# A change to a kernel

A Trainium2 kernel in raw Bass for eight cores. Each change is traced through the code before it is run; then its result is given, and at the end why.

## The inputs

From the reference program:

~~~python
kernel_name = 'mk_seq_preln_d1_jaxref_1024_0b9fb0'
def setup_inputs(seed: int = 0):
    np.random.seed(seed)
    _w = jnp.asarray
    def _L0_attn_setup():
        import jax, jax.numpy as jnp
        import numpy as np
        D_MODEL = 1024
        NUM_HEADS = 16
        HEAD_DIM = D_MODEL // NUM_HEADS
        BATCH = 4
        SEQ = 2048
        def circulant(x, c, b):
            d = c.shape[0]
            y = jnp.fft.irfft(jnp.fft.rfft(x, axis=-1) * jnp.fft.rfft(c), n=d, axis=-1)
            return y + b
        key = jax.random.key(seed)
        ks = jax.random.split(key, 9)
        scale = 1.0 / np.sqrt(D_MODEL)
        inp = {'x': jax.random.normal(ks[0], (BATCH, SEQ, D_MODEL), dtype=jnp.float32), 'wq_c': jax.random.normal(ks[1], (D_MODEL,), dtype=jnp.float32) * scale, 'wq_b': jnp.zeros((D_MODEL,), dtype=jnp.float32), 'wk_c': jax.random.normal(ks[2], (D_MODEL,), dtype=jnp.float32) * scale, 'wk_b': jnp.zeros((D_MODEL,), dtype=jnp.float32), 'wv_c': jax.random.normal(ks[3], (D_MODEL,), dtype=jnp.float32) * scale, 'wv_b': jnp.zeros((D_MODEL,), dtype=jnp.float32), 'wo_c': jax.random.normal(ks[4], (D_MODEL,), dtype=jnp.float32) * scale, 'wo_b': jnp.zeros((D_MODEL,), dtype=jnp.float32)}
        return inp
    _L0_attn_in = _L0_attn_setup()
    def _L0_ffn_setup():
        import jax, jax.numpy as jnp
        import numpy as np
        B, S, D = (1, 2048, 1024)
        E, K, F = (8, 2, 1408)
        NS = 2
        SCALE = 2.5
        def _swiglu_mlp(x, wg, wu, wd):
            return jax.nn.silu(x @ wg) * (x @ wu) @ wd
        key = jax.random.key(seed)
        ks = jax.random.split(key, 8)
        s = 0.02
        return {'hidden_states': jax.random.normal(ks[0], (B, S, D), jnp.float32), 'gate_w': jax.random.normal(ks[1], (E, D), jnp.float32) * s, 'w_gate': jax.random.normal(ks[2], (E, D, F), jnp.float32) * s, 'w_up': jax.random.normal(ks[3], (E, D, F), jnp.float32) * s, 'w_down': jax.random.normal(ks[4], (E, F, D), jnp.float32) * s, 'sw_gate': jax.random.normal(ks[5], (D, F * NS), jnp.float32) * s, 'sw_up': jax.random.normal(ks[6], (D, F * NS), jnp.float32) * s, 'sw_down': jax.random.normal(ks[7], (F * NS, D), jnp.float32) * s}
    _L0_ffn_in = _L0_ffn_setup()
    _d = {
        "L0_attn_x": _L0_attn_in["x"],
        "L0_attn_wq_c": _L0_attn_in["wq_c"],
        "L0_attn_wq_b": _L0_attn_in["wq_b"],
        "L0_attn_wk_c": _L0_attn_in["wk_c"],
        "L0_attn_wk_b": _L0_attn_in["wk_b"],
        "L0_attn_wv_c": _L0_attn_in["wv_c"],
        "L0_attn_wv_b": _L0_attn_in["wv_b"],
        "L0_attn_wo_c": _L0_attn_in["wo_c"],
        "L0_attn_wo_b": _L0_attn_in["wo_b"],
        "L0_ffn_gate_w": _L0_ffn_in["gate_w"],
        "L0_ffn_w_gate": _L0_ffn_in["w_gate"],
        "L0_ffn_w_up": _L0_ffn_in["w_up"],
        "L0_ffn_w_down": _L0_ffn_in["w_down"],
        "L0_ffn_sw_gate": _L0_ffn_in["sw_gate"],
        "L0_ffn_sw_up": _L0_ffn_in["sw_up"],
        "L0_ffn_sw_down": _L0_ffn_in["sw_down"],
    }
    _x0 = _d["L0_attn_x"]
    _d["L0_attn_x"] = jax.random.normal(jax.random.fold_in(jax.random.key(seed), 1), (4, 4096, 1024), dtype=_x0.dtype)
    del _x0
    return _d
~~~

## The kernel

This version passes the check below. Parts that the changes do not touch are left out, as marked.

~~~python
import numpy as np
import ml_dtypes
from contextlib import ExitStack
import concourse.bass as bass
import concourse.mybir as mybir
from concourse.bass_utils import run_bass_kernel_spmd
F32 = mybir.dt.float32
BF16 = mybir.dt.bfloat16
U32 = mybir.dt.uint32
I32 = mybir.dt.int32
AF = mybir.ActivationFunctionType
ALU = mybir.AluOpType
AX = mybir.AxisListType
SEQ, OWN, D = 4096, 2048, 1024
NDT = 8
NH, HD, NPAIR = 16, 64, 8
NTF, NTO = 32, 16
NCH = 4
E, F, FS = 8, 1408, 2816
NFT, NFS = 11, 22
EPS = 1e-5
PJOBS = 44
NG = 8
TS = 256
NSUB = TS // 128
NT = (2 * OWN + E * (TS - 1)) // TS
TPE = OWN // TS
TILE = [i // 2 + (i % 2) * ((NT + 1) // 2) for i in range(NT)]
GU_CUT = [(0, 4), (4, 4), (8, 3)]
DN_CUT = [(0, 6), (6, 5)]
NSTEP = NPAIR * NCH
NUNIT = 32 * NSTEP
NPJ = PJOBS * NPAIR
TURN_AT = 6
NXG = 8
DW = D + 32
NSWG = 5
def proj_order():
    for g in range(NG):
        if g < NCH:
            yield g
        yield 4 + g
        yield from range(12 + 4 * g, 16 + 4 * g)
PROJ = list(proj_order())
def fill_jobs():
    for tt in range(4):
        for half in range(2):
            yield "out", tt, half, 8, 4
    yield "stat", 0, 0, 30, 1
    yield "norm", 0, 0, 30, 1
    yield "rows", 0, 0, 60, 1
    for tt in range(4):
        yield "turn", tt, 0, 8, 1
# ... lines 54 to 67 left out
FILL = list(fill_jobs())
BANKED = ("out", "turn", "logit", "rank", "gate", "up", "down")
NFILL = sum(j[0] in BANKED for j in FILL)
FILL_NO = {j[:3]: sum(x[0] in BANKED for x in FILL[:i]) for i, j in enumerate(FILL)}
def fill_value(cc, kind, a=0, b=0):
    return NFILL * cc + FILL_NO[kind, a, b] + 1
def slot_value(cc, kind, a=0, b=0):
    return NPJ + fill_value(cc, kind, a, b)
def paced(costs, units, first, last):
    upto, m, spent, total = [], 0, 0, sum(costs)
    for u in range(units):
        while m < len(costs) and spent < total * (u + 1 - first) / (last - first):
            spent += costs[m]
            m += 1
        upto.append(m)
    return upto
PROJ_UPTO = paced([4 if j < 12 else 1 for j in PROJ for _ in range(8)], 32, 0, 32)
FILL_UPTO = paced([c for _, _, _, n, c in FILL for _ in range(n)], 256, TURN_AT + 2, 250)
assert PROJ_UPTO[-1] == 8 * PJOBS and FILL_UPTO[-1] == sum(j[3] for j in FILL)
def fill_at(u):
    lo, hi = FILL_UPTO[u - 1] if u else 0, FILL_UPTO[u]
    steps, ends, at = [], [], 0
    for i, (_, _, _, n, _) in enumerate(FILL):
        steps += [(i, k) for k in range(n) if lo <= at + k < hi]
        at += n
        if (n and lo < at <= hi) or (not n and lo < at <= hi):
            ends.append(i)
    return steps, ends
FILL_AT = [fill_at(u) for u in range(256)]
FILL_ENDS = [[FILL[i] for i in ends] for _, ends in FILL_AT]
def banks_begun(n, kt):
    c, p = n // NPAIR, n % NPAIR
    if c == 0:
        return min(NPJ, PJOBS * (p + 1) + -(-PROJ_UPTO[kt] // 8))
    at, begun = 0, 0
    for kind, _, _, k, _ in FILL:
        if kind in BANKED and at < FILL_UPTO[32 * p + kt]:
            begun += 1
        at += k
    return NPJ + NFILL * (c - 1) + begun
def build_program():
    nc = bass.Bass("TRN2", target_bir_lowering=False)
    xf = nc.dram_tensor("xf", [SEQ, D], F32, kind="ExternalInput").ap()
    cq = nc.dram_tensor("cq", [D, D], F32, kind="ExternalInput").ap()
    ck = nc.dram_tensor("ck", [D, D], F32, kind="ExternalInput").ap()
    cv = nc.dram_tensor("cv", [D, D], F32, kind="ExternalInput").ap()
    co = nc.dram_tensor("co", [D, D], F32, kind="ExternalInput").ap()
    bT = nc.dram_tensor("bT", [128, 4 * NDT], F32, kind="ExternalInput").ap()
    bo = nc.dram_tensor("bo", [128, D], F32, kind="ExternalInput").ap()
    gwT = nc.dram_tensor("gwT", [D, E], F32, kind="ExternalInput").ap()
    wgu = [nc.dram_tensor(f"wgu{k}", [E * 128, 2 * NDT * n * 128], F32, kind="ExternalInput").ap()
           for k, (f0, n) in enumerate(GU_CUT)]
    wdn = [nc.dram_tensor(f"wdn{k}", [E * 128, n * D], F32, kind="ExternalInput").ap()
           for k, (f0, n) in enumerate(DN_CUT)]
    swgu_f = nc.dram_tensor("swgu", [NFS, 128, 2 * NDT * 128], F32, kind="ExternalInput").ap()
    swdn_f = nc.dram_tensor("swdn", [4, 128, NFS * 256], F32, kind="ExternalInput").ap()
    swgu = nc.dram_tensor("swgub", [NFS, 128, 2 * NDT * 128], BF16, kind="Internal").ap()
    swdn = nc.dram_tensor("swdnb", [4, 128, NFS * 256], BF16, kind="Internal").ap()
    kd = nc.dram_tensor("kd", [NPAIR, 128, SEQ], BF16, kind="Internal").ap()
    vd = nc.dram_tensor("vd", [NPAIR, 128, 32 * 130], BF16, kind="Internal").ap()
    qd = nc.dram_tensor("qd", [NPAIR, 128, OWN], BF16, kind="Internal").ap()
    out = nc.dram_tensor("out", [OWN, D], F32, kind="ExternalOutput").ap()
    xs = nc.dram_tensor("xs", [E * OWN, DW], BF16, kind="Internal").ap()
    xr = xf.rearrange("(t p) d -> t p d", p=128)
    outr = out.rearrange("(t p) d -> t p d", p=128)
    with ExitStack() as ctx:
        En = ctx.enter_context
        def sem(name):
            return En(nc.semaphore(name))
        consts = En(nc.sbuf_tensor("consts", [128, 8], F32))
        C_EPS = consts[:, 0:1]
        C_NHALF = consts[:, 1:2]
        C_EIGHTH = consts[:, 3:4]
        C_M12 = consts[:, 4:5]
        identB = En(nc.sbuf_tensor("identB", [128, 128], BF16))
        before = En(nc.sbuf_tensor("before", [128, 128], BF16))
        onesB = En(nc.sbuf_tensor("onesB", [128, 128], BF16))
        biasT = En(nc.sbuf_tensor("biasT", [128, 4 * NDT], F32))
        gw_sb = En(nc.sbuf_tensor("gw_sb", [128, NDT, E], BF16))
        mv1 = En(nc.sbuf_tensor("mv1", [128, NTF, 2], F32))
        ln1 = En(nc.sbuf_tensor("ln1", [128, NTF], F32))
        rs1 = En(nc.sbuf_tensor("rs1", [128, NTF], F32))
        nm1 = En(nc.sbuf_tensor("nm1", [128, NTF], F32))
        rev8 = En(nc.sbuf_tensor("rev8", [128, E], F32))
        region = En(nc.sbuf_tensor("region", [128, E], F32))
        eidx = En(nc.sbuf_tensor("eidx", [128, E], F32))
        ones8 = En(nc.sbuf_tensor("ones8", [128, E], F32))
        tsk = En(nc.sbuf_tensor("tsk", [128, TPE], F32))
        tidx = En(nc.sbuf_tensor("tidx", [128, NT], F32))
        prow = En(nc.sbuf_tensor("prow", [128, NSUB], F32))
        pint = En(nc.sbuf_tensor("pint", [128, 1], I32))
        sel = [En(nc.sbuf_tensor(f"sel{k}", [128, NTO, E], F32)) for k in range(2)]
        posf = [En(nc.sbuf_tensor(f"posf{k}", [128, NTO], F32)) for k in range(2)]
        wtok = [En(nc.sbuf_tensor(f"wtok{k}", [128, NTO], F32)) for k in range(2)]
        pos_i = En(nc.sbuf_tensor("pos_i", [128, NTO, 2], U32))
        tokf = En(nc.sbuf_tensor("tokf", [128, NTO], F32))
        widx = En(nc.sbuf_tensor("widx", [128, NT], U32))
        xidx = En(nc.sbuf_tensor("xidx", [128, NT, NSUB], U32))
        lg = En(nc.sbuf_tensor("lg", [128, NTO, E], F32))
        rka = En(nc.sbuf_tensor("rka", [128, NTO, E], F32))
        rkb = En(nc.sbuf_tensor("rkb", [128, NTO, E], F32))
        rm = [En(nc.sbuf_tensor(f"rm{k}", [128, NTO], F32)) for k in range(4)]
        ez = lg
        mask = En(nc.sbuf_tensor("mask", [128, NTO, E], BF16))
        cum = En(nc.sbuf_tensor("cum", [128, NTO + 1, E], BF16))
        te = [En(nc.sbuf_tensor(f"te{k}", [128, E], F32)) for k in range(4)]
        tk = En(nc.sbuf_tensor("tk", [128, E, TPE], F32))
        again = En(nc.sbuf_tensor("again", [128, NT], F32))
        onehot = En(nc.sbuf_tensor("onehot", [128, NT, E], F32))
        padf = En(nc.sbuf_tensor("padf", [128, NT, NSUB], F32))
        wrow8 = En(nc.sbuf_tensor("wrow8", [128, 3 * E], F32))
        wrow = En(nc.sbuf_tensor("wrow", [128, 4], F32))
        oidx = En(nc.sbuf_tensor("oidx", [128, NXG], U32))
        ti = [En(nc.sbuf_tensor(f"ti{k}", [128, NT], F32)) for k in range(5)]
        st6 = En(nc.sbuf_tensor("st6", [128, 4, 12], F32))
        mv = En(nc.sbuf_tensor("mv", [128, NTO, 2], F32))
        lnv = En(nc.sbuf_tensor("lnv", [128, NTO], F32))
        rs2 = En(nc.sbuf_tensor("rs2", [128, NTO], F32))
        nm2 = En(nc.sbuf_tensor("nm2", [128, NTO], F32))
        spot = (nc.sbuf_base + 63) // 64 * 64
        def place(name, shape, dt):
            nonlocal spot
            t = nc.alloc_sbuf_tensor_at(name, shape, dt, offset=spot)
            size = 4 if dt == F32 else 2
            for n in shape[1:]:
                size *= n
            spot += size
            return t
        core_at = spot
        QTp = [place(f"QTp{i}", [128, OWN], BF16) for i in range(2)]
        KTp = [place(f"KTp{i}", [128, SEQ], BF16) for i in range(2)]
        Vp = [place(f"Vp{i}", [128, 32, 130], BF16) for i in range(2)]
        PT = place("PT", [128, 4, 1024], BF16)
        outT = [place(f"outT{i}", [128, NPAIR, 512], BF16) for i in range(2)]
        orow = place("orow", [128, 2, 4, 128], BF16)
        rinv = place("rinv", [128, 2, 2, 4], F32)
        core_end = spot
        xnT = place("xnT", [128, NDT, SEQ], BF16)
        cqp = [place(f"cqp{i}", [128, NDT, 128], BF16) for i in range(2)]
        ckp = [place(f"ckp{i}", [128, NDT, 128], BF16) for i in range(2)]
        cvp = [place(f"cvp{i}", [128, NDT, 128], BF16) for i in range(2)]
        xst_at = spot
        xst = place("xst", [128, 12, D], F32)
        xnst = place("xnst", [128, 4, D], BF16)
        assert spot <= 229344, spot
        spot = xst_at
        zero = place("zero", [128, 8 * DW], BF16)
        spot = core_end
        co_sb = place("co_sb", [128, NDT, D], BF16)
        bo_sb = place("bo_sb", [128, D], F32)
# ... lines 218 to 223 left out
        ghs = place("ghs", [128, 2, 512], BF16)
        sst_at = spot
        sst = [place(f"sst{i}", [128, 2, 256], F32) for i in range(4)]
        x1c_at = spot
        x1c = place("x1c", [128, 4, D], F32)
        shared_end = spot
        assert spot <= 229344, spot
        egu, edn = [[], []], [[], []]
        spot = core_at
        for k, (f0, n) in enumerate(GU_CUT):
            egu[0].append(place(f"egu0{k}", [128, 2, NDT, n * 128], BF16))
        for k, (f0, n) in enumerate(DN_CUT):
            edn[0].append(place(f"edn0{k}", [128, n, D], BF16))
        assert spot <= core_end
        spot = core_end
        for k, (f0, n) in enumerate(GU_CUT):
            egu[1].append(place(f"egu1{k}", [128, 2, NDT, n * 128], BF16))
        for k, (f0, n) in enumerate(DN_CUT):
            edn[1].append(place(f"edn1{k}", [128, n, D], BF16))
        xeT = [place(f"xeT{i}", [128, NDT, TS], BF16) for i in range(2)]
        eprod = [place(f"eprod{i}", [128, NFT, TS], BF16) for i in range(2)]
        egs = place("egs", [128, 2, TS], BF16)
        yst = [place(f"yst{i}", [128, D], F32) for i in range(4)]
        xg = [place(f"xg{s}", [128, DW], BF16) for s in range(NXG)]
        assert spot - (NXG - 4) * 2 * DW <= x1c_at and spot <= shared_end, (spot, x1c_at)
        psS = [En(nc.psum_tensor(f"psS{i}", [128, 1024], F32)) for i in range(2)]
        psO = En(nc.psum_tensor("psO", [128, 1024], F32))
        psP = [En(nc.psum_tensor(f"psP{i}", [128, 512], F32)) for i in range(2)]
        psPb = [psP[i][:].bitcast(BF16) for i in range(2)]
        psOv = psO[:].rearrange("p (h x) -> p h x", x=512)[:, :, 0:260].rearrange(
            "p h (q e) -> p h q e", e=65)
        psT = [psS[i // 2][:, 512 * (i % 2):512 * (i % 2) + 512].bitcast(BF16) for i in range(4)]
        psGU = [psS[i // 2][:, 512 * (i % 2):512 * (i % 2) + 512] for i in range(4)]
        psD = [psO[:, 512 * i:512 * i + 512] for i in range(2)]
        set_up = sem("set_up")
        bias_in, gw_in = sem("bias_in"), sem("gw_in")
        xa_in = [sem(f"xa_in{i}") for i in range(3)]
        var1, rs1_ok, nm1_ok, norm1, tr1 = sem("var1"), sem("rs1_ok"), sem("nm1_ok"), sem("norm1"), sem("tr1")
        xnt_v, xnt_s = sem("xnt_v"), sem("xnt_s")
        v_ones, zero_ok = sem("v_ones"), sem("zero_ok")
        wq_in = [sem(f"wq_in{i}") for i in range(2)]
        wk_in = [sem(f"wk_in{i}") for i in range(2)]
        wv_in = [sem(f"wv_in{i}") for i in range(2)]
        proj, fill, slot_ev = sem("proj"), sem("fill"), sem("slot_ev")
# ... lines 268 to 272 left out
        sh_cast = sem("sh_cast")
        co_in, bo_in, x_in, bo_add = sem("co_in"), sem("bo_in"), sem("x_in"), sem("bo_add")
        vstep = sem("vstep")
        var_ok, rs_ok, norm2 = sem("var_ok"), sem("rs_ok"), sem("norm2")
        logit_ok, exp_ok, mask_ok = sem("logit_ok"), sem("exp_ok"), sem("mask_ok")
        pos_ok, w_ok, sc_st, xs_zero = sem("pos_ok"), sem("w_ok"), sem("sc_st"), sem("xs_zero")
        swg_in = [sem(f"swg_in{i}") for i in range(NSWG)]
        swd_in = [sem(f"swd_in{i}") for i in range(2)]
        th_ok = sem("th_ok")
        acc_st = sem("acc_st")
        sst_st = [sem(f"sst_st{i}") for i in range(4)]
        tab_ok, row_ok = sem("tab_ok"), sem("row_ok")
        egu_in = [[sem(f"egu_in{b}{k}") for k in range(len(GU_CUT))] for b in range(2)]
        edn_in = [[sem(f"edn_in{b}{k}") for k in range(len(DN_CUT))] for b in range(2)]
        xg_in = [sem(f"xg_in{s}") for s in range(NXG)]
        xtr, xe_ev = sem("xtr"), sem("xe_ev")
        g_mm, u_mm, g_silu, prod_ev = sem("g_mm"), sem("u_mm"), sem("g_silu"), sem("prod_ev")
        down, y_ev = sem("down"), sem("y_ev")
        y_st = [sem(f"y_st{i}") for i in range(4)]
        NZERO = E * OWN // 1024
        LAST = NCH - 1
        blk = En(nc.Block())
        @blk.gpsimd
        def _(e):
            e.memset(consts[:, 0:1], EPS)
            e.memset(consts[:, 1:2], -0.5)
            e.memset(consts[:, 3:4], 0.125)
            e.memset(consts[:, 4:5], -12.0)
            def load_pair(p):
                cols = slice(128 * p, 128 * (p + 1))
                if p >= 2:
                    e.wait_ge(proj, PJOBS * (p - 1))
                e.dma_start(out=cqp[p % 2][:], in_=cq.rearrange("(t p) n -> p t n", p=128)[:, :, cols]
                            ).then_inc(wq_in[p % 2], 16)
                e.dma_start(out=ckp[p % 2][:], in_=ck.rearrange("(t p) n -> p t n", p=128)[:, :, cols]
                            ).then_inc(wk_in[p % 2], 16)
                e.dma_start(out=cvp[p % 2][:], in_=cv.rearrange("(t p) n -> p t n", p=128)[:, :, cols]
                            ).then_inc(wv_in[p % 2], 16)
# ... lines 311 to 329 left out
            for i in range(TPE):
                e.memset(tsk[:, i:i + 1], float(TS * i))
            for i in range(NT):
                e.memset(tidx[:, i:i + 1], float(TILE[i]))
            for T in range(NTO):
# ... lines 335 to 347 left out
            def add_bo(cc):
                e.wait_ge(x_in, 16 * (cc + 1))
                for tt in range(4):
                    e.tensor_tensor(x1c[:, tt, :], x1c[:, tt, :], bo_sb[:], ALU.add).then_inc(bo_add, 1)
            def scatter(cc):
                e.wait_ge(pos_ok, cc + 1)
                e.wait_ge(w_ok, 2 * cc + 2)
                if cc == 0:
                    e.wait_ge(xs_zero, 16 * NZERO)
                for tt in range(4):
                    for k in range(2):
                        e.indirect_dma_start(
                            out=xs, out_offset=bass.IndirectOffsetOnAxis(ap=pos_i[:, 4 * cc + tt, k:k + 1], axis=0),
                            in_=xn2r[:, tt, :], in_offset=None).then_inc(sc_st, 16)
            e.wait_ge(bo_in, 16)
            add_bo(0)
            for cc in range(LAST):
                scatter(cc)
                add_bo(cc + 1)
                for q in range(4):
                    for pr in range(2):
                        k = 2 * q + pr
                        e.wait_ge(slot_ev, slot_value(cc, "down", q, pr))
                        if k == 0:
                            e.wait_ge(acc_st, 16 * (cc + 1))
                        e.dma_start(out=outr[4 * cc + 2 * pr:4 * cc + 2 * pr + 2, :, 256 * q:256 * q + 256].rearrange("t p d -> p t d"),
                                    in_=sst[k % 4][:], accum_op=ALU.add).then_inc(sst_st[k % 4], 16)
            last_row = e.to_reg(E * 128 - 1)
            def load_expert_gu(i, k):
                f0, n = GU_CUT[k]
                if i >= 2:
                    e.wait_ge(u_mm, NFT * (i - 2) + f0 + n)
                e.indirect_dma_start(
                    out=egu[i % 2][k][:].rearrange("p a t f -> p (a t f)"), out_offset=None, in_=wgu[k],
                    in_offset=bass.IndirectOffsetOnAxis(ap=widx[:, i:i + 1], axis=0),
                    bounds_check=last_row, oob_is_err=False).then_inc(egu_in[i % 2][k], 16)
            def load_expert_dn(i, k):
                if i >= 2:
                    e.wait_ge(down, 2 * NSUB * (i - 1))
                e.indirect_dma_start(
                    out=edn[i % 2][k][:].rearrange("p f d -> p (f d)"), out_offset=None, in_=wdn[k],
                    in_offset=bass.IndirectOffsetOnAxis(ap=widx[:, i:i + 1], axis=0),
                    bounds_check=last_row, oob_is_err=False).then_inc(edn_in[i % 2][k], 16)
            def load_tokens(i):
                for s in range(NSUB):
                    m = NSUB * i + s
                    if m >= NXG:
                        e.wait_ge(xtr, m - NXG + 1)
                        e.wait_ge(row_ok, m - NXG + 1)
                    e.indirect_dma_start(
                        out=xg[m % NXG][:], out_offset=None, in_=xs,
                        in_offset=bass.IndirectOffsetOnAxis(ap=xidx[:, i, s:s + 1], axis=0)).then_inc(xg_in[m % NXG], 16)
            last_token = e.to_reg(OWN - 1)
            def add_rows(i):
                if i == 0:
                    e.wait_ge(acc_st, 16 * NCH)
                    for k in range(4):
                        e.wait_ge(sst_st[k], 16 * 2 * LAST)
                else:
                    for r in range(NSUB * (i - 1), NSUB * i):
                        e.wait_ge(y_st[r % 4], 16 * (r // 4 + 1))
                for r in range(NSUB * i, NSUB * (i + 1)):
                    e.wait_ge(y_ev, 2 * (r + 1))
                    e.indirect_dma_start(
                        out=out, out_offset=bass.IndirectOffsetOnAxis(ap=oidx[:, r % NXG:r % NXG + 1], axis=0),
                        in_=yst[r % 4][:], in_offset=None, bounds_check=last_token, oob_is_err=False,
                        compute_op=ALU.add).then_inc(y_st[r % 4], 16)
            scatter(LAST)
            e.wait_ge(tab_ok, 1)
            e.wait_ge(pv, NUNIT)
            e.wait_ge(fill, fill_value(LAST, "out", 3, 1))
            for k in range(len(GU_CUT)):
                load_expert_gu(0, k)
            for k in range(len(DN_CUT)):
                load_expert_dn(0, k)
            load_expert_gu(1, 0)
            e.wait_ge(tab_ok, 2)
            e.wait_ge(sc_st, 16 * 8 * NCH)
            e.wait_ge(slot_ev, slot_value(LAST, "up", NFS - 1))
            for i in range(4):
                e.wait_ge(sst_st[i], 16 * 2 * LAST)
            load_tokens(0)
            load_tokens(1)
            for k in range(1, len(GU_CUT)):
                load_expert_gu(1, k)
            load_expert_dn(1, 0)
            e.wait_ge(fill, fill_value(LAST, "down", 2, 1))
            load_expert_dn(1, 1)
            e.wait_ge(acc_st, 16 * NCH)
            load_tokens(2)
            load_tokens(3)
            for i in range(2, NT):
                if 4 <= i + 2 < NT:
                    load_tokens(i + 2)
                for k in range(len(GU_CUT)):
                    load_expert_gu(i, k)
                add_rows(i - 2)
                for k in range(len(DN_CUT)):
                    load_expert_dn(i, k)
            add_rows(NT - 2)
            add_rows(NT - 1)
            for i in range(4):
                e.wait_ge(y_st[i], 16 * ((NT * NSUB + 3 - i) // 4))
        @blk.sync
        def _(e):
            for g in range(NG):
                if g >= 3:
                    e.wait_ge(norm1, 4 * (g - 2))
                e.dma_start(out=xst[:, (4 * g) % 12:(4 * g) % 12 + 4, :],
                            in_=xr[4 * g:4 * g + 4].rearrange("t p d -> p t d")).then_inc(xa_in[g % 3], 16)
            for p in range(NPAIR):
                e.wait_ge(slot_ev, PJOBS * (p + 1))
                e.dma_start(out=kd[p], in_=KTp[p % 2][:]).then_inc(kv_st[p % 2], 16)
                e.dma_start(out=vd[p], in_=Vp[p % 2][:].rearrange("p a b -> p (a b)")).then_inc(kv_st[p % 2], 16)
                e.dma_start(out=qd[p], in_=QTp[p % 2][:]).then_inc(kv_st[p % 2], 16)
                if p == 0:
                    e.wait_ge(zero_ok, 1)
                for k in range(2 * p, 2 * p + 2):
                    e.dma_start(out=xs[1024 * k:1024 * (k + 1)].rearrange("(p r) d -> p (r d)", p=128),
                                in_=zero[:]).then_inc(xs_zero, 16)
            def load_kv(n):
                c, p, b = n // NPAIR, n % NPAIR, n % 2
                if c == 1:
                    e.wait_ge(kv_st[b], 48 * 4)
                e.wait_ge(pv, 32 * (n - 1))
                e.dma_start(out=KTp[b][:], in_=kd[p]).then_inc(kv_in[b], 16)
                e.dma_start(out=Vp[b][:].rearrange("p a b -> p (a b)"), in_=vd[p]).then_inc(kv_in[b], 16)
                e.dma_start(out=QTp[b][:, 512 * c:512 * c + 512], in_=qd[p][:, 512 * c:512 * c + 512]
                            ).then_inc(kv_in[b], 16)
            def load_x(cc):
                e.dma_start(out=x1c[:], in_=xr[4 * cc:4 * cc + 4].rearrange("t p d -> p t d")).then_inc(x_in, 16)
            def load_swg(cc, f):
                k = NFS * cc + f
                if k >= NSWG:
                    e.wait_ge(fill, fill_value((k - NSWG) // NFS, "up", (k - NSWG) % NFS))
                e.dma_start(out=swg[k % NSWG][:].rearrange("p a t f -> p (a t f)"), in_=swgu[f]
                            ).then_inc(swg_in[k % NSWG], 16)
            def load_swd(cc, q):
                k = 4 * cc + q
                if k >= 2:
                    e.wait_ge(fill, fill_value((k - 2) // 4, "down", (k - 2) % 4, 1))
                e.dma_start(out=swd[k % 2][:].rearrange("p f d -> p (f d)"), in_=swdn[q]).then_inc(swd_in[k % 2], 16)
            def first_loads(cc):
                for f in range(NSWG):
                    load_swg(cc, f)
                for q in range(2):
                    load_swd(cc, q)
            def after_job(cc, kind, a, b):
                if kind == "rows" and cc < LAST:
                    e.wait_ge(slot_ev, slot_value(cc, "out", 3, 1))
                    e.dma_start(out=outr[4 * cc:4 * cc + 4].rearrange("t p d -> p t d"), in_=x1c[:]).then_inc(acc_st, 16)
                if kind == "wts" and cc < LAST:
                    e.wait_ge(norm2, 4 * (cc + 1))
                    e.wait_ge(acc_st, 16 * (cc + 1))
                    load_x(cc + 1)
                if kind == "up" and a + NSWG < NFS:
                    load_swg(cc, a + NSWG)
                if kind == "down" and b == 1 and a < 2:
                    load_swd(cc, a + 2)
# ... lines 507 to 524 left out
            e.wait_ge(slot_ev, slot_value(LAST, "down", 3, 1))
            e.dma_start(out=outr[4 * LAST:4 * LAST + 4].rearrange("t p d -> p t d"), in_=x1c[:]).then_inc(acc_st, 16)
            e.wait_ge(acc_st, 16 * NCH)
        @blk.tensor
        def _(e):
            free_at = [None, None]
            begun = 0
            def take_bank():
                nonlocal begun
                b = begun % 2
                if free_at[b]:
                    e.wait_ge(*free_at[b])
                begun += 1
                free_at[b] = (slot_ev, begun)
                return b
            e.wait_ge(set_up, 4)
            bank = 0
            def project(p, m):
# ... lines 543 to 553 left out
                if j < 4:
                    ins = e.matmul(pj[:], cqp[b][:, dt, :], xnT[:, dt, j * 512:(j + 1) * 512],
                                   start=(dt == 0), stop=(dt == NDT - 1))
                elif j < 12:
                    kc = j - 4
                    ins = e.matmul(pj[:], ckp[b][:, dt, :], xnT[:, dt, kc * 512:(kc + 1) * 512],
# ... lines 560 to 567 left out
            def project_group(g):
                nonlocal first
                e.wait_ge(xnt_v, 2 * (g + 1))
                e.wait_ge(xnt_s, 2 * (g + 1))
                while first < 8 * PJOBS and PROJ[first // 8] in ((g,) if g < NCH else ()) + (4 + g,) + tuple(
                        range(12 + 4 * g, 16 + 4 * g)):
                    project(0, first)
                    first += 1
# ... lines 576 to 587 left out
            def values(u):
                n, kt = u // 32, u % 32
                e.wait_ge(ex, u + 1)
                if kt == 0 and n >= 1:
                    e.wait_ge(o_rows, n)
                for h in range(2):
                    for qb in range(4):
                        ins = e.matmul(psO[:, 512 * h + 65 * qb:512 * h + 65 * qb + 65],
                                       PT[:, u % 4, 512 * h + 128 * qb:512 * h + 128 * qb + 128],
                                       Vp[n % 2][:, kt, 65 * h:65 * h + 65],
                                       start=(kt == 0 and qb == 0), stop=(kt == 31), skip_group_check=True)
                ins.then_inc(pv, 1)
            def turn_rows(n):
                b = begun % 2
                e.wait_ge(o_rows, n + 1)
                e.wait_ge(*free_at[b])
                for qb in range(4):
                    ins = e.transpose(psPb[b][:, 128 * qb:128 * qb + 128], orow[:, n % 2, qb, :], identB[:])
                ins.then_inc(turned, 1)
                free_at[b] = (turn_ev, n + 1)
            def fill_step(cc, i, k):
# ... lines 609 to 645 left out
                elif kind == "rank":
                    tt = k // 2
                    T = 4 * cc + tt
# ... lines 649 to 702 left out
            def token_tiles(i):
                for s in range(NSUB):
                    m = NSUB * i + s
                    e.wait_ge(xg_in[m % NXG], 16 * (m // NXG + 1))
                    if m >= 2:
                        e.wait_ge(xe_ev, m - 1)
                    else:
                        e.wait_ge(*free_at[m % 2])
                    for dt in range(NDT):
                        ins = e.transpose(psPb[m % 2][:, dt * 128:(dt + 1) * 128],
                                          xg[m % NXG][:, dt * 128:(dt + 1) * 128], identB[:])
                    ins.then_inc(xtr, 1)
            token_tiles(0)
            e.wait_ge(ex, NUNIT)
            for i in range(NT):
                b, lvl = i % 2, 16 * (i // 2 + 1)
                e.wait_ge(xe_ev, NSUB * (i + 1))
                for k, (f0, nf) in enumerate(GU_CUT):
                    e.wait_ge(egu_in[b][k], lvl)
# ... lines 722 to 743 left out
                for s in range(NSUB):
                    for half in range(2):
                        n = 2 * (NSUB * i + s) + half
                        if n >= 2:
                            e.wait_ge(y_ev, n - 1)
                        for f in range(NFT):
                            k = 0 if f < DN_CUT[1][0] else 1
# ... lines 751 to 756 left out
            def columns_out(t):
                e.wait_ge(tr1, t + 1)
                e.activation(xnT[:, :, t * 128:(t + 1) * 128],
                             psT[t % 4].rearrange("p (dt c) -> p dt c", c=128), AF.Copy).then_inc(xnt_s, 1)
# ... lines 761 to 817 left out
        def _(e):
            nstep = 0
            def step(ins):
                nonlocal nstep
                nstep += 1
                ins.then_inc(vstep, 1)
                e.wait_ge(vstep, nstep)
            def wide(ap, like):
                return bass.broadcast_tensor_aps(like, ap)[1]
            taken = 0
            def project_out(p, i):
# ... lines 829 to 840 left out
                if j < 4:
                    e.tensor_scalar(QTp[b][:, j * 512:(j + 1) * 512], pj[:], biasT[:, p:p + 1],
                                    None, ALU.add).then_inc(slot_ev, 1)
                elif j < 12:
                    kc = j - 4
                    e.tensor_scalar(KTp[b][:, kc * 512:(kc + 1) * 512], pj[:],
                                    biasT[:, NDT + p:NDT + p + 1], None, ALU.add).then_inc(slot_ev, 1)
                else:
                    e.tensor_copy(Vp[b][:, j - 12, :].rearrange("p (a b) -> p a b", b=65)[:, :, 0:64],
                                  pj[:, 0:128].rearrange("p (a b) -> p a b", b=64)).then_inc(slot_ev, 1)
                taken += 1
            def group_out(g):
                for t in (4 * g, 4 * g + 2):
                    e.wait_ge(tr1, t + 1)
                    e.tensor_copy(xnT[:, :, t * 128:(t + 1) * 128],
                                  psT[t % 4].rearrange("p (dt c) -> p dt c", c=128)).then_inc(xnt_v, 1)
            def first_pair_out(g):
                for _ in range(6 if g < NCH else 5):
                    project_out(0, taken)
            for g in range(NG):
# ... lines 861 to 869 left out
                e.scalar_tensor_tensor(nm1[:, Ts], mv1[:, Ts, 0], -1.0, rs1[:, Ts], ALU.mult,
                                       ALU.mult).then_inc(nm1_ok, 1)
                if g >= 1:
                    group_out(g - 1)
# ... lines 874 to 878 left out
            def normalise(n):
                e.wait_ge(pv, (n + 1) * 32)
                e.reciprocal(rinv[:, n % 2], psOv[:, :, :, 64]).then_inc(o_inv, 1)
                e.wait_ge(o_inv, n + 1)
                if n >= 2:
                    e.wait_ge(turned, n - 1)
                o = psOv[:, :, :, 0:64]
                r = wide(rinv[:, n % 2].rearrange("p h (q o) -> p h q o", o=1), o)
                e.tensor_tensor(orow[:, n % 2].rearrange("p q (h d) -> p h q d", d=64), o, r,
                                ALU.mult).then_inc(o_rows, 1)
            def columns_out(n, bank):
                c, p = n // NPAIR, n % NPAIR
                e.wait_ge(turned, n + 1)
                if c >= 2 and p == 0:
                    e.wait_ge(fill, fill_value(c - 2, "out", 3, 1))
                e.tensor_scalar(outT[c % 2][:, p, :], psPb[bank][:, 0:512],
                                biasT[:, 2 * NDT + p:2 * NDT + p + 1], None, ALU.add).then_inc(turn_ev, 1)
            def route_choose(cc, ps):
                Ts = slice(4 * cc, 4 * cc + 4)
                a, b = rka[:, Ts, :], rkb[:, Ts, :]
                def per(ap):
                    return wide(ap[:, Ts].rearrange("p (t o) -> p t o", o=1), a)
                def row(ap):
                    return wide(ap[:].rearrange("p (o e) -> p o e", o=1), a)
# ... lines 903 to 918 left out
                T = 4 * cc + 3
                e.tensor_tensor(cum[:, T + 1, :], cum[:, T, :], mask[:, T, :], ALU.add).then_inc(mask_ok, 1)
                e.tensor_tensor(ez[:, Ts, :], lg[:, Ts, :], per(rm[0]), ALU.subtract).then_inc(logit_ok, 1)
                e.tensor_tensor(rm[3][:, Ts], rm[2][:, Ts], rm[0][:, Ts], ALU.subtract).then_inc(logit_ok, 1)
            def route_place(cc, ps):
# ... lines 924 to 927 left out
                e.tensor_tensor(a, wide(region[:].rearrange("p (o e) -> p o e", o=1), a),
                                ps[:, 0:32].rearrange("p (t e) -> p t e", e=E), ALU.add).then_inc(slot_ev, 1)
                e.wait_ge(slot_ev, slot_value(cc, "rank"))
                for k in range(2):
# ... lines 932 to 960 left out
            def tile_table():
# ... lines 962 to 969 left out
                step(e.tensor_scalar(ti[0][:, 0:1], upto[:, 7:8], -1.0, None, ALU.add))
                step(e.tensor_scalar(ti[1][:], tidx[:], ti[0][:, 0:1], None, ALU.min))
                step(e.tensor_tensor(again[:], tidx[:], ti[1][:], ALU.is_gt))
                yield
                def per_tile(ap):
                    return wide(ap[:].rearrange("p (i o) -> p i o", o=1), a)
                def per_expert(ap):
                    return wide(ap[:].rearrange("p (o e) -> p o e", o=1), a)
                step(e.tensor_tensor(a, per_expert(upto), per_tile(ti[1]), ALU.is_le))
                step(e.reduce_sum(ti[2][:], a, axis=AX.X))
                step(e.tensor_tensor(b, a, per_expert(ntile), ALU.mult))
                step(e.reduce_sum(ti[3][:], b, axis=AX.X))
                step(e.tensor_scalar(ti[4][:], ti[2][:], 128.0, prow[:, 0:1], ALU.mult, ALU.add))
                step(e.tensor_tensor(ti[0][:, 2:NT], ti[2][:, 2:NT], ti[2][:, 0:NT - 2], ALU.is_equal))
                step(e.scalar_tensor_tensor(ti[4][:, 2:NT], ti[0][:, 2:NT], float(E * 128), ti[4][:, 2:NT],
                                            ALU.mult, ALU.add))
                e.tensor_copy(widx[:], ti[4][:]).then_inc(tab_ok, 1)
                yield
                step(e.tensor_tensor(ti[3][:], ti[1][:], ti[3][:], ALU.subtract))
                step(e.tensor_tensor(onehot[:], per_expert(eidx), per_tile(ti[2]), ALU.is_equal))
                step(e.tensor_tensor(b, onehot[:], per_expert(cnt), ALU.mult))
                e.wait_ge(tab_ok, 1)
                step(e.reduce_sum(ti[4][:], b, axis=AX.X))
                step(e.tensor_scalar(ti[4][:], ti[4][:], -1.0, None, ALU.add))
                step(e.tensor_scalar(ti[3][:], ti[3][:], float(TS), None, ALU.mult))
                step(e.scalar_tensor_tensor(ti[3][:], again[:], float(OWN), ti[3][:], ALU.mult, ALU.add))
                yield
                tis = bo_sb[:, 512:512 + NT * NSUB].rearrange("p (i s) -> p i s", s=NSUB)
                for s in range(NSUB):
                    step(e.tensor_scalar(tis[:, :, s], ti[3][:], prow[:, s:s + 1], None, ALU.add))
                    step(e.tensor_tensor(padf[:, :, s], tis[:, :, s], ti[4][:], ALU.is_gt))
                    step(e.tensor_tensor(tis[:, :, s], tis[:, :, s], ti[4][:], ALU.min))
                    step(e.scalar_tensor_tensor(tis[:, :, s], ti[2][:], float(OWN), tis[:, :, s], ALU.mult, ALU.add))
                step(e.tensor_scalar(padf[:], padf[:], float(OWN), None, ALU.mult))
                e.tensor_copy(xidx[:], tis).then_inc(tab_ok, 1)
            rest = tile_table()
            def after_job(cc, kind, a, b):
# ... lines 1007 to 1012 left out
                if kind == "out":
                    e.wait_ge(bo_add, 4 * cc + a + 1)
                    x1 = x1c[:, a, b * 512:(b + 1) * 512]
                    e.tensor_tensor(x1, x1, ps[:], ALU.add).then_inc(slot_ev, 1)
                    e.wait_ge(slot_ev, slot_value(cc, kind, a, b))
                    step(e.bn_stats(st6[:, a, 6 * b:6 * b + 6], x1))
                    if b == 1:
                        e.bn_aggr(mv[:, 4 * cc + a, :], st6[:, a, :]).then_inc(var_ok, 1)
                elif kind == "norm":
                    e.wait_ge(rs_ok, 2 * cc + 2)
                    step(e.scalar_tensor_tensor(nm2[:, Ts], mv[:, Ts, 0], -1.0, rs2[:, Ts], ALU.mult, ALU.mult))
                    if cc >= 1:
                        e.wait_ge(sc_st, 16 * 8 * cc)
                    for tt in range(4):
                        T = 4 * cc + tt
                        e.tensor_scalar(xn2r[:, tt, 0:D], x1c[:, tt, :], rs2[:, T:T + 1], nm2[:, T:T + 1],
                                        ALU.mult, ALU.add).then_inc(norm2, 1)
                elif kind == "turn":
                    e.tensor_copy(xn2T[:, :, a * 128:(a + 1) * 128],
                                  psb.rearrange("p (dt c2) -> p dt c2", c2=128)).then_inc(slot_ev, 1)
                elif kind == "logit":
                    route_choose(cc, ps)
                elif kind == "rank":
                    route_place(cc, ps)
                elif kind == "wts":
                    route_weigh(cc)
                elif kind == "gate":
                    e.wait_ge(th_ok, NFS * cc + a + 1)
                    e.scalar_tensor_tensor(ghs[:, a % 2, :], gth[:, a % 2, :], 1.0, ps[:], ALU.add,
                                           ALU.mult).then_inc(slot_ev, 1)
                elif kind == "up":
                    e.wait_ge(slot_ev, slot_value(cc, "gate", a))
                    e.scalar_tensor_tensor(sprod[:, a, :], ghs[:, a % 2, :], 0.5, ps[:], ALU.mult,
                                           ALU.mult).then_inc(slot_ev, 1)
                elif kind == "down":
                    k = 2 * a + b
                    if cc == LAST:
                        x1 = x1c[:, 2 * b:2 * b + 2, 256 * a:256 * a + 256]
                        e.tensor_tensor(x1, x1, ps[:].rearrange("p (t d) -> p t d", d=256), ALU.add).then_inc(slot_ev, 1)
                    else:
                        if cc or k >= 4:
                            e.wait_ge(sst_st[k % 4], 16 * (2 * cc + k // 4))
                        e.tensor_copy(sst[k % 4][:], ps[:].rearrange("p (t d) -> p t d", d=256)).then_inc(slot_ev, 1)
                if cc == LAST and kind == "up" and a >= 8:
                    next(rest, None)
            for n in range(NSTEP):
                c, p = n // NPAIR, n % NPAIR
# ... lines 1060 to 1075 left out
                after_job(LAST, kind, a, b)
            for _ in rest:
                pass
            def token_columns(i):
                for s in range(NSUB):
                    m = NSUB * i + s
                    e.wait_ge(xtr, m + 1)
                    if i >= 2:
                        e.wait_ge(u_mm, NFT * (i - 1))
                    elif m == 0:
                        for k in range(4):
                            e.wait_ge(sst_st[k], 16 * 2 * LAST)
                    e.tensor_copy(xeT[i % 2][:, :, s * 128:(s + 1) * 128],
                                  psPb[m % 2].rearrange("p (dt c2) -> p dt c2", c2=128)).then_inc(xe_ev, 1)
                    x = xg[m % NXG]
                    parts = x[:, D:D + 24].rearrange("p (k e) -> p k e", e=E)
                    step(e.tensor_tensor(wrow8[:].rearrange("p (k e) -> p k e", e=E), parts,
                                         wide(onehot[:, i:i + 1, :], parts), ALU.mult))
                    step(e.reduce_sum(wrow[:, m % 4:m % 4 + 1], wrow8[:], axis=AX.X))
                    e.scalar_tensor_tensor(oidx[:, m % NXG:m % NXG + 1], x[:, D + 24:D + 25], padf[:, i, s:s + 1],
                                           x[:, D + 28:D + 29], ALU.add, ALU.add).then_inc(row_ok, 1)
            token_columns(0)
            for i in range(NT):
                b = i % 2
                for f in range(NFT):
                    j = NFT * i + f
                    if f == 0 and i >= 2:
                        e.wait_ge(down, 2 * NSUB * (i - 1))
                    e.wait_ge(g_silu, j + 1)
                    e.wait_ge(u_mm, j + 1)
                    e.tensor_tensor(eprod[b][:, f, :], egs[:, j % 2, :], psGU[(2 * j + 1) % 4][:, 0:TS],
                                    ALU.mult).then_inc(prod_ev, 1)
                if i + 1 < NT:
                    token_columns(i + 1)
                for s in range(NSUB):
                    r = NSUB * i + s
                    if r >= 4:
                        e.wait_ge(y_st[r % 4], 16 * (r // 4))
                    for half in range(2):
                        n = 2 * r + half
                        e.wait_ge(down, n + 1)
                        e.tensor_scalar(yst[r % 4][:, half * 512:(half + 1) * 512], psD[n % 2],
                                        wrow[:, r % 4:r % 4 + 1], None, ALU.mult).then_inc(y_ev, 1)
    return nc
def _circulant(c):
    c = np.asarray(c, np.float32)
    idx = (np.arange(D)[None, :] - np.arange(D)[:, None]) % D
    return np.ascontiguousarray(c[idx])
def _biasT(b):
    return np.ascontiguousarray(np.asarray(b, np.float32).reshape(NDT, 128).T)
def _gate_up(g, u, f0, n):
    fs = slice(f0 * 128, (f0 + n) * 128)
    both = np.stack([g[..., fs], u[..., fs]], axis=-3)
    both = both.reshape(both.shape[:-2] + (NDT, 128, n * 128))
    both = np.moveaxis(both, -2, -4)
    return np.ascontiguousarray(both.reshape(both.shape[:-4] + (128, 2 * NDT * n * 128)))
def make_inputs(inputs):
    x = np.ascontiguousarray(np.asarray(inputs["L0_attn_x"], np.float32))
    wg, wu, wd, sg, su, sd = (np.asarray(inputs["L0_ffn_" + n], np.float32) for n in (
        "w_gate", "w_up", "w_down", "sw_gate", "sw_up", "sw_down"))
    base = {
# ... lines 1137 to 1140 left out
        "bT": np.ascontiguousarray(np.concatenate(
            [_biasT(inputs["L0_attn_wq_b"]), _biasT(inputs["L0_attn_wk_b"]),
             _biasT(inputs["L0_attn_wv_b"]), _biasT(inputs["L0_attn_wo_b"])],
            axis=1)),
        "bo": np.ascontiguousarray(np.broadcast_to(np.asarray(inputs["L0_attn_wo_b"], np.float32), (128, D))),
        "gwT": np.ascontiguousarray(
# ... lines 1147 to 1157 left out
    for core in range(8):
# ... lines 1159 to 1161 left out
        m["xf"] = np.ascontiguousarray(
            np.concatenate([xb[h * OWN:(h + 1) * OWN],
                            xb[(1 - h) * OWN:(2 - h) * OWN]], axis=0))
        in_maps.append(m)
    return in_maps
def kernel(**inputs):
    nc = build_program()
    in_maps = make_inputs(inputs)
    res = run_bass_kernel_spmd(nc, in_maps, core_ids=list(range(8)))
    y = np.empty((4, SEQ, D), np.float32)
    for core in range(8):
        b, h = core // 2, core % 2
        y[b, h * OWN:(h + 1) * OWN] = res.results[core]["out"]
    return y
~~~

## The check

Each version is built for the chip and then run in the instruction-level simulator with its race detector on. The run must end, and the outputs must be finite and agree with the reference within bounds. A version can fail by a data race, a semaphore race, a deadlock, NaN or inf, wrong values, a read of memory that it has not written, or a refusal by the build. The simulator fills memory that was never written with NaN and refuses most reads of bytes that still belong to an earlier tile.

## Change 1, to the kernel above

~~~diff
--- before.py
+++ after.py
@@ -32,6 +32,7 @@
 NUNIT = 32 * NSTEP
 NPJ = PJOBS * NPAIR
 TURN_AT = 6
+NY = 6
 NXG = 8
 DW = D + 32
 NSWG = 5
@@ -176,7 +177,7 @@
         onehot = En(nc.sbuf_tensor("onehot", [128, NT, E], F32))
         padf = En(nc.sbuf_tensor("padf", [128, NT, NSUB], F32))
         wrow8 = En(nc.sbuf_tensor("wrow8", [128, 3 * E], F32))
-        wrow = En(nc.sbuf_tensor("wrow", [128, 4], F32))
+        wrow = En(nc.sbuf_tensor("wrow", [128, NXG], F32))
         oidx = En(nc.sbuf_tensor("oidx", [128, NXG], U32))
         ti = [En(nc.sbuf_tensor(f"ti{k}", [128, NT], F32)) for k in range(5)]
         st6 = En(nc.sbuf_tensor("st6", [128, 4, 12], F32))
@@ -246,6 +247,8 @@
         yst = [place(f"yst{i}", [128, D], F32) for i in range(4)]
         xg = [place(f"xg{s}", [128, DW], BF16) for s in range(NXG)]
         assert spot - (NXG - 4) * 2 * DW <= x1c_at and spot <= shared_end, (spot, x1c_at)
+        yst += [place(f"yst{i}", [128, D], F32) for i in range(4, NY)]
+        assert spot <= 229344, spot
         psS = [En(nc.psum_tensor(f"psS{i}", [128, 1024], F32)) for i in range(2)]
         psO = En(nc.psum_tensor("psO", [128, 1024], F32))
         psP = [En(nc.psum_tensor(f"psP{i}", [128, 512], F32)) for i in range(2)]
@@ -288,7 +291,7 @@
         xtr, xe_ev = sem("xtr"), sem("xe_ev")
         g_mm, u_mm, g_silu, prod_ev = sem("g_mm"), sem("u_mm"), sem("g_silu"), sem("prod_ev")
         down, y_ev = sem("down"), sem("y_ev")
-        y_st = [sem(f"y_st{i}") for i in range(4)]
+        y_st = [sem(f"y_st{i}") for i in range(NY)]
         NZERO = E * OWN // 1024
         LAST = NCH - 1
         blk = En(nc.Block())
@@ -405,13 +408,13 @@
                         e.wait_ge(sst_st[k], 16 * 2 * LAST)
                 else:
                     for r in range(NSUB * (i - 1), NSUB * i):
-                        e.wait_ge(y_st[r % 4], 16 * (r // 4 + 1))
+                        e.wait_ge(y_st[r % NY], 16 * (r // NY + 1))
                 for r in range(NSUB * i, NSUB * (i + 1)):
                     e.wait_ge(y_ev, 2 * (r + 1))
                     e.indirect_dma_start(
                         out=out, out_offset=bass.IndirectOffsetOnAxis(ap=oidx[:, r % NXG:r % NXG + 1], axis=0),
-                        in_=yst[r % 4][:], in_offset=None, bounds_check=last_token, oob_is_err=False,
-                        compute_op=ALU.add).then_inc(y_st[r % 4], 16)
+                        in_=yst[r % NY][:], in_offset=None, bounds_check=last_token, oob_is_err=False,
+                        compute_op=ALU.add).then_inc(y_st[r % NY], 16)
             scatter(LAST)
             e.wait_ge(tab_ok, 1)
             e.wait_ge(pv, NUNIT)
@@ -441,13 +444,15 @@
                     load_tokens(i + 2)
                 for k in range(len(GU_CUT)):
                     load_expert_gu(i, k)
-                add_rows(i - 2)
+                if i >= 3:
+                    add_rows(i - 3)
                 for k in range(len(DN_CUT)):
                     load_expert_dn(i, k)
+            add_rows(NT - 3)
             add_rows(NT - 2)
             add_rows(NT - 1)
-            for i in range(4):
-                e.wait_ge(y_st[i], 16 * ((NT * NSUB + 3 - i) // 4))
+            for i in range(NY):
+                e.wait_ge(y_st[i], 16 * ((NT * NSUB + NY - 1 - i) // NY))
         @blk.sync
         def _(e):
             for g in range(NG):
@@ -1091,7 +1096,7 @@
                     parts = x[:, D:D + 24].rearrange("p (k e) -> p k e", e=E)
                     step(e.tensor_tensor(wrow8[:].rearrange("p (k e) -> p k e", e=E), parts,
                                          wide(onehot[:, i:i + 1, :], parts), ALU.mult))
-                    step(e.reduce_sum(wrow[:, m % 4:m % 4 + 1], wrow8[:], axis=AX.X))
+                    step(e.reduce_sum(wrow[:, m % NXG:m % NXG + 1], wrow8[:], axis=AX.X))
                     e.scalar_tensor_tensor(oidx[:, m % NXG:m % NXG + 1], x[:, D + 24:D + 25], padf[:, i, s:s + 1],
                                            x[:, D + 28:D + 29], ALU.add, ALU.add).then_inc(row_ok, 1)
             token_columns(0)
@@ -1109,13 +1114,15 @@
                     token_columns(i + 1)
                 for s in range(NSUB):
                     r = NSUB * i + s
-                    if r >= 4:
-                        e.wait_ge(y_st[r % 4], 16 * (r // 4))
+                    if r >= NY:
+                        e.wait_ge(y_st[r % NY], 16 * (r // NY))
+                    elif r == 4:
+                        e.wait_ge(acc_st, 16 * NCH)
                     for half in range(2):
                         n = 2 * r + half
                         e.wait_ge(down, n + 1)
-                        e.tensor_scalar(yst[r % 4][:, half * 512:(half + 1) * 512], psD[n % 2],
-                                        wrow[:, r % 4:r % 4 + 1], None, ALU.mult).then_inc(y_ev, 1)
+                        e.tensor_scalar(yst[r % NY][:, half * 512:(half + 1) * 512], psD[n % 2],
+                                        wrow[:, r % NXG:r % NXG + 1], None, ALU.mult).then_inc(y_ev, 1)
     return nc
 def _circulant(c):
     c = np.asarray(c, np.float32)
~~~

### Trace

1. The diff, hunk by hunk.
   - `NY = 6`: new ring depth for `yst`.
   - `wrow`: 4 columns become NXG = 8.
   - `yst4`, `yst5`: placed after `xg`, with an assert against 229344.
   - `y_st`: 4 semaphores become 6.
   - `add_rows`: row r uses `yst[r % 6]` and `y_st[r % 6]`; `oidx[:, r % NXG]` stays at 8 slots.
   - Pool main loop: `add_rows(i - 2)` becomes `add_rows(i - 3)` for i >= 3. The tail gains `add_rows(NT - 3)`, and the final waits cover 6 semaphores.
   - Vector `token_columns`: `wrow[m % 8]`.
   - Vector row loop: waits on `y_st[r % 6]` for r >= 6, and on `acc_st` at r == 4.

2. Constants. NT = (4096 + 2040) // 256 = 23, NSUB = 2, so rows r run 0..45. The final wait is (46 + 5 - i) // 6: 8 for i = 0..3 and 7 for i = 4, 5. Since 46 = 7*6 + 4, slots 0..3 do receive 8 stores and slots 4 and 5 receive 7. The counts agree.

3. Space. The core block is 8192 + 16384 + 16640 + 8192 + 16384 + 2048 + 64 = 67904 bytes. The expert part after `core_end` is 45056 + 22528 + 8192 + 11264 + 1024 + 16384 + 16896 = 121344, and the two new buffers add 8192, giving 129536. The first-phase layout from the same `core_end` takes 65536 + 12288 + 49152 + 8192 = 135168 under the same limit. The new end is therefore 5632 bytes lower than a layout that already fits. `wrow` adds at most 16 bytes to the base, and the small tensors before it total roughly 9 KB, which with the 16 KiB DMA scratch stays below the 26272 that the first-phase layout leaves. Space closes.

4. Do `yst4` and `yst5` land on live bytes? They follow `xg` and can cover part of `x1c`. First writes are r = 4 and r = 5 on Vector, after `e.wait_ge(acc_st, 16 * NCH)`. That value needs all four `x1c` stores, and the last is issued by Sync after `slot_value(LAST, "down", 3, 1)`, the final add into `x1c`. If they reach into `sst`, Vector has waited `sst_st[k]` at 16*2*LAST in `token_columns(0)`. The overlay closes. Lines 218 to 223 are left out, but those buffers lie below `sst`.

5. `wrow` lifetime. It is written and read on Vector only. `token_columns(i + 1)` writes slots (2i+2) % 8 and (2i+3) % 8 before rows 2i and 2i+1 are read; the slots are distinct. The write goes through `step`, which waits for its completion. No fault here.

6. Deadlock question: can Vector's wait for row r - 6 block the store it needs? Rows of tile i wait for the stores of tile i - 3. Pool issues those at its trip i, after `load_expert_gu(i, k)`, which needs only `u_mm` of tile i - 2. `add_rows(i - 3)` needs `y_ev` of tile i - 3 and `y_st` of tile i - 4. Neither depends on rows of tile i. `load_expert_dn(i)` follows and needs `down` through tile i - 2, whose loads were issued in earlier trips. At the tail, `add_rows(20)`, `(21)`, `(22)` are issued in order while Vector's tile 22 needs tile 19, issued at trip 22. There is no cycle.

7. `yst` ring. Vector writes row 6 after `y_st[0]` >= 16, row 45 (slot 3) after 16*7 = 112, which is row 39's store. Row r + 6 cannot be stored before row r is counted, so each semaphore has one store in flight. The accumulating DMAs into `out` are separated by tile through the waits on tile i - 1, as before, with the index updated to `16 * (r // NY + 1)`. This holds.

8. The `oidx` ring. Question: is slot r % 8 read by the store before Vector overwrites it? Writer: `e.scalar_tensor_tensor(oidx[:, m % NXG:m % NXG + 1], ...)` in `token_columns`. Reader: the offset operand in `add_rows`, `oidx[:, r % NXG:r % NXG + 1]`. Row 0 and m = 8 share slot 0. The value m = 8 is written by `token_columns(4)`, which Vector runs in its trip i = 3 after tile 3's products and before tile 3's rows.

9. Vector's store waits before that point: its trips 0..2 handle rows 0..5, none with r >= 6. The only wait among them is `acc_st` at r = 4. So no `y_st` wait precedes the write of m = 8. In the version before, trip 2 handled rows 4 and 5, waiting `y_st[0]` and `y_st[1]` at 16, which ordered tile 0's stores before `token_columns(4)`. The deeper ring removes that ordering.

10. Can another chain order it? `token_columns(4)` waits for:
    - `xtr` >= 9: needs the transposes of row group 8, hence `xg_in[0]` from `load_tokens(4)`, which Pool issues at its trip 2.
    - `u_mm` >= 33, and through tile 3's products `u_mm` >= 44: needs `load_expert_gu(3, k)`, which Pool issues at trip 3.
    - its own earlier rows through 5: need `load_expert_dn(2)`, issued at trip 2.
    
    `add_rows(0)` is now issued at Pool's trip 3, after `load_expert_gu(3, k)`. None of these waits requires `add_rows(0)` to have been issued, let alone finished. `load_expert_dn(3)` comes after it, but tile 3's rows follow `token_columns(4)`. In the other direction, `add_rows(0)` waits `acc_st`, `sst_st` and `y_ev` up to 4, none of which holds Vector back. The parts left out on the tensor queue can add waits, but tensor has no printed reason to wait on `y_st`.

11. A middle trip: tile 10, rows 20 and 21, slots 4 and 5. `add_rows(10)` is issued at Pool's trip 13. `token_columns(14)`, m = 28 and 29, the same slots, runs in Vector's trip 13 before its rows. Vector's last store wait is row 25 in trip 12, for row 19, tile 9. Tile 10 is again uncovered. The last is `token_columns(22)` against `add_rows(18)`. The pair recurs for every tile 0..18.

12. The Trainium skill's architecture overview says engines run in parallel and synchronise only through semaphores, so a Vector write to SBUF against a Pool-issued indirect DMA's offset read needs one. No printed wait supplies it. If the write wins, rows of tile 0 would be added at tile 4's addresses.

13. Weighing. Space, overlay, counts and liveness close. The `oidx` slot is the first fault: an unordered SBUF write and read on every schedule. Wrong values would only follow on an unlucky timing. The forecast is a data race on `oidx`, first between `token_columns(4)` and `add_rows(0)`.

Verdict before the run: it fails with a data race (chance of passing: 6 in 100).

### Result

The version failed with a data race.

~~~text
RaceCondition: Single-core race (core 0)
WRITE(oidx) without proper synchronization with prior op READ(oidx) that updates y_st0 to 16, but this WRITE only waited on y_st0 >= 0.
Prior Instruction I-490 :  PL DMACopy out=[dt.float32@out_set:[[1024, 2048], [1, 1024]]] in=[dt.float32@yst0_98_set:[[1024, 128], [1, 1024]], dt.uint32@oidx_set:[[8, 128], [1, 1]], R[Pool_val_2047_394]] queue=qPoolDynamic mode=Copy oob_is_err=False cce_op=AluOpType.add single_packet=False ant_dge_precooked=False  update:S[y_st0]+=16
Current Instruction I-34451 : DVE TensorScalarPtr out=[dt.uint32@oidx_set:[[8, 128], [1, 1]]] in=[dt.bfloat16@xg0_102_set+1048:[[1056, 128], [1, 1]], dt.float32@padf_set+8:[[46, 128], [1, 1]], dt.bfloat16@xg0_102_set+1052:[[1056, 128], [1, 1]]] op0=AluOpType.add reverse0=False op1=AluOpType.add reverse1=False apply_transpose=False is_tensor_scalar_addr=False is_scalar_tensor_tensor=True is_tensor_tensor_scan=False negate_second_output=False  update:S[row_ok]++1
~~~

## Trying a fix

Steps 8 to 10 found this: the READ(oidx) updating y_st0 to 16 is row 0's store in `add_rows(0)`, and the DVE write is m = 8 (xg0, padf+8), with y_st0 >= 0. Vector waits trail by six rows, so `oidx` needs ten slots, without another Vector wait.

~~~diff
--- before.py
+++ after.py
@@ -34,4 +34,5 @@
 TURN_AT = 6
 NY = 6
+NOI = NY + 2 * NSUB
 NXG = 8
 DW = D + 32
@@ -179,5 +180,5 @@
         wrow8 = En(nc.sbuf_tensor("wrow8", [128, 3 * E], F32))
         wrow = En(nc.sbuf_tensor("wrow", [128, NXG], F32))
-        oidx = En(nc.sbuf_tensor("oidx", [128, NXG], U32))
+        oidx = En(nc.sbuf_tensor("oidx", [128, NOI], U32))
         ti = [En(nc.sbuf_tensor(f"ti{k}", [128, NT], F32)) for k in range(5)]
         st6 = En(nc.sbuf_tensor("st6", [128, 4, 12], F32))
@@ -413,5 +414,5 @@
                     e.wait_ge(y_ev, 2 * (r + 1))
                     e.indirect_dma_start(
-                        out=out, out_offset=bass.IndirectOffsetOnAxis(ap=oidx[:, r % NXG:r % NXG + 1], axis=0),
+                        out=out, out_offset=bass.IndirectOffsetOnAxis(ap=oidx[:, r % NOI:r % NOI + 1], axis=0),
                         in_=yst[r % NY][:], in_offset=None, bounds_check=last_token, oob_is_err=False,
                         compute_op=ALU.add).then_inc(y_st[r % NY], 16)
@@ -1098,5 +1099,5 @@
                                          wide(onehot[:, i:i + 1, :], parts), ALU.mult))
                     step(e.reduce_sum(wrow[:, m % NXG:m % NXG + 1], wrow8[:], axis=AX.X))
-                    e.scalar_tensor_tensor(oidx[:, m % NXG:m % NXG + 1], x[:, D + 24:D + 25], padf[:, i, s:s + 1],
+                    e.scalar_tensor_tensor(oidx[:, m % NOI:m % NOI + 1], x[:, D + 24:D + 25], padf[:, i, s:s + 1],
                                            x[:, D + 28:D + 29], ALU.add, ALU.add).then_inc(row_ok, 1)
             token_columns(0)
~~~

With NOI = 10, m = 10 and 11 are written in Vector's trip 4, after rows 6 and 7 waited for the stores of rows 0 and 1. Generally m - 10 was waited for at row m - 4, in the preceding trip. The two extra columns cost eight bytes before alignment, within step 3's space. No wait is added, so liveness stays. A hidden overlay race around `yst4` and `yst5` remains the main risk, though the printed waits appear to cover it. Chance of passing: 88 in 100.

The patched version passed the check.

The pass confirms that ten `oidx` columns give every reuse a store wait that precedes it, that the space assert holds in the build, and that the `yst4` and `yst5` overlay holds in the simulator. The patched version was not run on a chip. The patch cures the fault: it adds no wait, keeps the six-deep ring and the later `add_rows(i - 3)`, and gives up only eight bytes per partition before alignment.

## Why change 1 failed

The rule is from the Trainium skill: engines run in parallel and only semaphores order them. A column of offsets may be rewritten only after a wait or an explicit drain that covers the store that last read it. In the kernel before the change, row 4 in Vector's trip 2 waited `y_st[0]` for 16, ahead of m = 8. A chip is exposed too: a late Pool would scatter tile 0's rows at tile 4's addresses (not run).

The trace in hindsight. The reasoning reached the reported pair. Steps 8 and 9 decided it, and both hold. Step 10 then tested the other chains and found none; the reported race settles its one open doubt, the left-out tensor lines, for this pair. The patched version keeps the space, overlay and deadlock arrangements that steps 3, 4 and 6 closed, apart from 8 more bytes for `oidx`, and its pass agrees with them.

To carry over. When a store ring is deepened or its stores are issued later, recount every other ring that those stores read, offset columns included: find the wait that precedes each column's next write and check that it still covers the store that last read it.
